# A change to a kernel

A Trainium2 kernel in raw Bass. Each change is traced through the code before it is run; then its result is given, and at the end why.

## The inputs

From the reference program:

~~~python
kernel_name = 'mk_gnn_resnorm_d2_gnn_r8_3a8b81'
~~~

The reference program's inputs, by name, type and shape:

~~~text
x: float32 [1250, 512]
src: int32 [21250]
dst: int32 [21250]
edge_attr_20: float32 [21250, 20]
edge_attr_3: float32 [21250, 3]
edge_weight: float32 [21250]
L0_gnn_Ws_self: float32 [3, 512, 512]
L0_gnn_Ws_neigh: float32 [3, 512, 512]
L0_gnn_bs: float32 [3, 512]
L1_gnn_W_in2f_s: float32 [128, 128]
L1_gnn_W_in2f_v: float32 [128, 128]
L1_gnn_Wf1: float32 [20, 128]
L1_gnn_bf1: float32 [128]
L1_gnn_Wf2: float32 [128, 768]
L1_gnn_bf2: float32 [768]
L1_gnn_W1_s: float32 [256, 128]
L1_gnn_W1_v: float32 [256, 128]
L1_gnn_W2_s: float32 [128, 128]
L1_gnn_W2_v: float32 [128, 128]
~~~

## The kernel

This version passes the check below. Parts that the changes do not touch are left out, as marked.

~~~python
from contextlib import ExitStack
import concourse.bass as bass
from concourse import mybir
F32 = mybir.dt.float32
F32R = mybir.dt.float32r
BF16 = mybir.dt.bfloat16
I32 = mybir.dt.int32
I16 = mybir.dt.int16
ALU = mybir.AluOpType
ACT = mybir.ActivationFunctionType
AX = mybir.AxisListType
P = 128
LN_EPS = 1e-5
PI = 3.141592653589793
Y0 = (1.0 / (4.0 * PI)) ** 0.5
Y1 = (3.0 / (4.0 * PI)) ** 0.5
REC = 32
C_ONE, C_CUT, C_DIR, C_DST, C_OWN = 20, 21, 22, 25, 26
NF = C_ONE + 1
M_SCALED, M_SA, M_SB, M_VA, M_ALL = 0, 1, 2, 3, 6
N_SUMS = 8
def plan(n_nodes, n_edges):
    nb = -(-n_nodes // P)
    gt = 4
    gsz = gt * P
    groups = (n_edges + nb * (gsz - 1)) // gsz
    groups += 1 - groups % 2
    ep = max(k for k in range(1, P + 1) if n_edges % k == 0)
    return nb, gt, gsz, groups, ep, n_edges // ep
def over_groups(engine, groups, body):
    body(0, 0)
    body(1, 1)
    with engine.Fori(0, (groups - 5) // 2, 1) as i:
        body(2 * i + 2, 0)
        body(2 * i + 3, 1)
    body(groups - 3, 0)
    body(groups - 2, 1)
    body(groups - 1, 0)
def gnn_resnorm(nc, x, src, dst, edge_f, edge_r, edge_w, ws_self, ws_neigh, bs,
                w_in_s, w_in_v, wf1, bf1, w_f2, bf2, w1_s, w1_v, w2_s, w2_v, out):
    N, D = x.shape
    E = src.shape[0]
    LAYERS = ws_self.shape[0]
    C = w_in_s.shape[0]
    K = D // P
    NB, GT, GSZ, G, EP, ET = plan(N, E)
    T = G * GT
    NP = NB * P
    TAIL = N - (NB - 1) * P
    SH = GSZ.bit_length() - 1
    SLICES = [(s, min(s + 512, NP)) for s in range(0, NP, 512)]
    ST = 5
    assert C == P and D == 4 * P and ET % (2 * ST) == 0 and GSZ == 1 << SH and LAYERS == 3
    slots = nc.dram_tensor("edge_slots", (P * T, REC), F32, kind="Internal").ap()
    table = nc.dram_tensor("node_rows", (NP, D), F32, kind="Internal").ap()
    with ExitStack() as ctx:
        def sb(name, shape, dt=F32):
            return ctx.enter_context(nc.sbuf_tensor(name, shape, dt))
        def sem(name):
            return ctx.enter_context(nc.semaphore(name))
        def at(offset, name, shape, dt=F32):
            return nc.alloc_sbuf_tensor_at(name, shape, dt, offset=offset)
        ps = ctx.enter_context(nc.psum_tensor("ps", [P, 8, 512], F32))
        psf = ps[:, :, :].rearrange("p b n -> p (b n)")
        bias = sb("bias", [P, D])
        WIN = sb("WIN", [P, 2, P])
        WF1 = sb("WF1", [P, P], F32R)
        wf1_raw = sb("wf1_raw", [P, P])
        x_in = sb("x_in", [P, 4, D])
        tmp = sb("tmp", [P, 2, 2, D])
# ... lines 71 to 97 left out
        R_AT = -(-nc.sbuf_base // 64) * 64
        R_HT = R_AT + 4 * NB * NP
        R_G = R_HT + 8 * K * NP
        R_WS = R_G + 8 * NB * D
        R_WN = R_WS + 8 * K * D
        R_RAW = R_WN + 8 * K * D
        assert R_RAW + 4 * K * D + 4 * ET <= nc.sbuf_usable_end, (R_RAW + 4 * K * D + 4 * ET, nc.sbuf_usable_end)
        AT = at(R_AT, "AT", [P, NB * NP])
        AT_r = at(R_AT, "AT_r", [P, NB, NP], F32R)
        HT = at(R_HT, "HT", [P, 2, K, NP], F32R)
        GN = at(R_G, "GN", [P, 2, NB, D], F32R)
# ... lines 109 to 135 left out
        SHARE = T // 2
        share = at(R_WS, "share", [P, SHARE * REC])
        oh_dst = at(R_WN, "oh_dst", [P, 4, NP], BF16)
        oh_own = at(R_WN + 8 * NP, "oh_own", [P, 4, P], BF16)
        deg_part = at(R_WN, "deg_part", [P, NP])[:, :]
        NC = 1024
        counts_sb = x_in[:, :, :].rearrange("p u n -> p (u n)")
        X = at(R_WN, "X", [P, NB, D])
        XT = at(R_HT + 4 * K * NP, "XT", [P, K, NP])
        TAB = at(R_AT + 4 * K * NP, "TAB", [P, K, NP])
        NA = N_SUMS * P
        agg = at(R_AT, "agg", [P, NB * NA])
        o = R_AT + 4 * NB * NA
        WF = at(o, "WF", [P, 2, 4, P], F32R)
        W1 = at(o + 4096, "W1", [P, 2, 2, P])
# ... lines 151 to 156 left out
        wf2 = at(o + 3072, "wf2_scaled", [P, 4, P])
        wf1_part = at(o + 5120, "wf1_part", [P, 2, P], F32R)
        rows = at(R_WS, "rows", [P, 2, GT, D])
        o = R_HT
        hid = at(o, "hid", [P, 2, 2, GSZ], F32R)
        o += 16 * GSZ
        h_full = at(o, "h_full", [P, GSZ])[:, :]
        o += 4 * GSZ
        f_t = at(o, "f_t", [P, GSZ], F32R)[:, :]
        o += 4 * GSZ
        h_exp, h_ln = (at(o + 4 * GSZ * i, f"hid_{i}", [P, GSZ])[:, :] for i in range(2))
        o += 8 * GSZ
        h_abs = tmp[:, 0, 0, :]
        rec_f = at(o, "rec_f", [P, GT, 4, 32])
        o += 4 * GT * P
        rec_hi = at(o, "rec_hi", [P, GT, NF], F32R)
        o += -(-4 * GT * NF // 64) * 64
        assert o <= R_HT + 4 * K * NP
        vb = at(o, "vb", [P, 4, 3, P])
        vb_hi = at(o + 48 * P, "vb_hi", [P, 4, 3, P], F32R)
        vb_lo = at(o + 96 * P, "vb_lo", [P, 4, 3, P], F32R)
        o += 144 * P
        hot = at(o, "hot", [P, 4, P], F32R)
        o += 16 * P
        dots = x_in[:, :, 0:3 * P].rearrange("p u (i f) -> p u i f", i=3)
        msg = at(R_G + 4 * T * REC, "msg", [P, 4, M_ALL, P])
        assert 4 * T * REC + 16 * M_ALL * P <= 8 * NB * D
        assert o <= R_G
        agg_t = at(R_HT, "agg_t", [P, 2, 8, P])
        sv = at(R_HT + 8192, "sv", [P, 2, 4, P])
        s_tmp = at(R_HT + 12288, "s_tmp", [P, 2, 3, P])
        s = {name: sem(name) for name in (
            "edges_loaded", "x_loaded_0", "x_loaded_1", "x_loaded_2", "x_loaded_3", "weights_loaded",
            "edge_weights_loaded", "raw_loaded", "bias_loaded", "w_hi", "w_split", "pads_written",
            "consts_made", "zeroed", "sort_step", "counts_ready", "blocks_known", "totals_ready", "edge_copied", "norm_sq",
            "norm_ready", "staged", "scattered_0", "scattered_1", "rec_loaded", "rec_split",
            "one_hots", "tile_summed", "block_added", "counts_copied", "counts_added", "deg_part", "deg_ready", "inv_ready",
            "max_ready", "max_turned", "many_ready", "at_ready", "h_turned", "ht_hi", "ht_done", "g_ready", "g_hi",
            "g_done", "dense_ready", "dense_step", "h_ready", "z_ready", "x_turned", "xt_copied", "var_ready", "std_ready", "x1_ready", "table_ready", "table_copied",
            "table_written", "prep", "staged_f", "f_turned", "ft_copied", "hid_ready",
            "hid_abs", "hid_exp", "hid_ln", "hid_done", "w_ready", "msg_ready", "dot_step", "dot_begun", "act_turns", "hid_full", "hid_hi", "vb_hi", "vb_lo", "rec_hi",
            "va_ready", "edges_summed", "agg_added", "agg_zeroed", "idx_copied",
            "turns", "agg_turned", "agg_copied", "s_ready", "s_step", "v_copied", "sv_ready", "o_ready",
            "z_step", "out_ready", "written")}
        gathered = [[sem(f"gathered_{h}_{k}") for k in range(GT)] for h in range(2)]
        block = ctx.enter_context(nc.Block())
        def atleast(eng, semaphore, value):
            if not isinstance(value, int) or value > 0:
                eng.wait_ge(semaphore, value)
        class Chain:
            def __init__(self, eng, semaphore):
                self.eng, self.semaphore, self.n = eng, semaphore, 0
            def __call__(self, instruction):
                instruction.then_inc(self.semaphore, 1)
                self.n += 1
                self.eng.wait_ge(self.semaphore, self.n)
        PREPARED = 15
        SORTED = 24
        HALVES = ET // ST
        @block.sync
        def _(sp):
            sp.dma_start(dst_i, dst.rearrange("(p t) -> p t", p=EP)).then_inc(s["edges_loaded"], 16)
            sp.dma_start(src_i, src.rearrange("(p t) -> p t", p=EP)).then_inc(s["edges_loaded"], 16)
            sp.dma_start(r_raw, edge_r.rearrange("(p t) c -> p (t c)", p=EP)).then_inc(s["edges_loaded"], 16)
            sp.dma_start(w_raw, edge_w.rearrange("(p t) -> p t", p=EP)).then_inc(s["edges_loaded"], 16)
            sp.dma_start(f_raw, edge_f.rearrange("(p t) c -> p (t c)", p=EP)).then_inc(s["edges_loaded"], 16)
            sp.dma_start(raw[:, :, :], ws_neigh[0, :, :].rearrange("(k p) n -> p k n", p=P)).then_inc(s["raw_loaded"], 16)
            def load_x(b, load):
                n = P if b < NB - 1 else TAIL
                sp.dma_start(x_in[0:n, load % 4, :], x[b * P:b * P + n, :]).then_inc(s[f"x_loaded_{load % 4}"], 16)
            for b in range(4):
                load_x(b, b)
# ... lines 229 to 233 left out
            sp.wait_ge(s["zeroed"], 3)
            for buf, w in ((WIN[:, 0, :], w_in_s), (WIN[:, 1, :], w_in_v), *((wf1_raw[q:q + NF - 1, :], wf1) for q in range(0, P, 32)),
                           *((wf1_raw[q + NF - 1:q + NF, :], bf1.rearrange("(a f) -> a f", a=1))
                             for q in range(0, P, 32))):
                sp.dma_start(buf, w).then_inc(s["weights_loaded"], 16)
# ... lines 239 to 262 left out
            for buf, w in ((rec[:, :], slot_rows), (wf2_raw[:, :], w_f2),
                           (W1[:, 0, :, :], w1_s.rearrange("(f u) c -> f u c", u=2)),
                           (W1[:, 1, :, :], w1_v.rearrange("(f u) c -> f u c", u=2)),
                           (W2[:, 0, :], w2_s), (W2[:, 1, :], w2_v)):
                sp.dma_start(buf, w).then_inc(s["edge_weights_loaded"], 16)
            sp.wait_ge(s["z_ready"], NB)
            sp.dma_start(bf_raw, bf2[0:4 * P].rearrange("(a f) -> a f", a=1).to_broadcast([3, 4 * P])
                         ).then_inc(s["edge_weights_loaded"], 16)
            for b in range(NB):
                sp.wait_ge(s["table_copied"], b + 1)
                sp.dma_start(table[b * P:(b + 1) * P, :],
                             TAB[:, :, b * P:(b + 1) * P]).then_inc(s["table_written"], 16)
            for b in range(NB):
                n = P if b < NB - 1 else TAIL
# ... lines 277 to 280 left out
        def _(pool):
# ... lines 282 to 294 left out
            pool.iota(iota_g[:, :, :], pattern=[[1, G], [0, NB]], base=0, channel_multiplier=0,
                      allow_small_or_imprecise_dtypes=True).then_inc(s["consts_made"], 1)
            pool.iota(iota_n[:, :], pattern=[[1, NP]], base=0, channel_multiplier=0).then_inc(s["consts_made"], 1)
            pool.wait_ge(s["pads_written"], 64)
            with pool.Fori(0, HALVES // 2, 1) as i:
                for h in range(2):
                    pool.wait_ge(s["staged"], 4 * i + 2 * h + 2)
                    pool.sem_inc(s["turns"], 1)
                    for k in range(ST):
                        pool.indirect_dma_start(
                            out=slots[:, :], out_offset=bass.IndirectOffsetOnAxis(ap=stage_idx[:, h, k:k + 1], axis=0),
                            in_=stage[:, h, k, :], in_offset=None).then_inc(s[f"scattered_{h}"], 16)
            pool.wait_ge(s["blocks_known"], 1)
            pool.wait_ge(s["prep"], 1)
            def add_counts(g, h):
                pool.wait_ge(s["counts_copied"], g + 1)
                atleast(pool, s["counts_added"], g)
                pool.sem_inc(s["turns"], 1)
                b = nc.gpsimd.value_load(group_block[0:1, bass.ds(g, 1)], min_val=0, max_val=NB - 1)
                a = AT[:, bass.ds(b * NP, NC)]
                pool.tensor_tensor(a, a, counts_sb[:, h * NC:(h + 1) * NC], ALU.add).then_inc(s["counts_added"], 1)
            over_groups(pool, G, add_counts)
            pool.wait_ge(s["rec_split"], 5)
            pool.wait_ge(s["table_written"], 16 * NB)
            def copy_index(g, h):
                atleast(pool, s["msg_ready"], 16 * (g - 1))
                pool.tensor_copy(gather_idx[:, h, :], dst_idx[:, bass.ds(g * GT, GT)]).then_inc(s["idx_copied"], 1)
                pool.wait_ge(s["idx_copied"], g + 1)
                pool.sem_inc(s["turns"], 1)
            def gather(h, k):
                pool.indirect_dma_start(
                    out=rows[:, h, k, :], out_offset=None, in_=table[:, :],
                    in_offset=bass.IndirectOffsetOnAxis(ap=gather_idx[:, h, k:k + 1], axis=0),
                ).then_inc(gathered[h][k], 16)
            def edge_group(g, h):
# ... lines 330 to 332 left out
                for k in range(GT):
# ... lines 334 to 336 left out
                    if k == 1 and left >= 2:
                        pool.wait_ge(s["rec_hi"], 2 * (g + 2) + 1)
                        split_features(g + 2)
                    pool.wait_ge(s["vb_hi"], n + 1)
                    atleast(pool, s["edges_summed"], n - 3)
                    pool.tensor_tensor(vb_lo[:, k, :, :], vb[:, k, :, :], vb_hi[:, k, :, :].bitcast(F32),
                                       ALU.subtract).then_inc(s["vb_lo"], 1)
                    if k == 1 and left >= 1:
                        split_hidden(g + 1, 1 - h)
            def split_features(g):
                pool.tensor_tensor(rec_f[:, :, 2:4, 0:NF],
                                   rec[:, bass.ds(g * GT * REC, GT * REC)].rearrange("p (k u c) -> p k u c", u=1, c=REC)
                                   [:, :, :, 0:NF].to_broadcast([P, GT, 2, NF]),
                                   rec_hi[:, :, :].rearrange("p k (u c) -> p k u c", u=1).bitcast(F32)
                                   .to_broadcast([P, GT, 2, NF]), ALU.subtract).then_inc(s["staged_f"], 1)
            def split_hidden(g, h):
                pool.wait_ge(s["hid_hi"], g + 1)
                pool.tensor_tensor(hid[:, h, 1, :], h_full, hid[:, h, 0, :].bitcast(F32), ALU.subtract
                                   ).then_inc(s["hid_done"], 1)
            copy_index(0, 0)
            for k in range(GT):
                gather(0, k)
            pool.wait_ge(s["prep"], PREPARED)
            for g in range(2):
                pool.wait_ge(s["rec_hi"], 2 * g + 1)
                split_features(g)
            split_hidden(0, 0)
            over_groups(pool, G, edge_group)
        @block.scalar
        def _(act):
            act.preload_act_table_set("natural_log_exp_and_others")
            er = E_rec.rearrange("p (t c) -> p t c", c=REC)
            act.wait_ge(s["edges_loaded"], 80)
            act.activation(er[:, :, C_DST], dst_i, ACT.Copy).then_inc(s["edge_copied"], 1)
            act.activation(er[:, :, C_CUT], w_raw, ACT.Copy).then_inc(s["edge_copied"], 1)
            act.activation(er[:, :, 0:20], f_raw.rearrange("p (t c) -> p t c", c=20), ACT.Copy).then_inc(s["edge_copied"], 1)
            act.wait_ge(s["norm_sq"], 1)
            act.activation(norm[:, 0:ET], norm[:, ET:2 * ET], ACT.Sqrt).then_inc(s["norm_ready"], 1)
            act.preload_act_table_set("natural_log_exp_and_others")
            def w_hi(w, n):
                act.wait_ge(s["raw_loaded"], 16 * (n + 1))
                act.activation(w[:, 0, :, :], raw[:, :, :], ACT.Copy).then_inc(s["w_hi"], 1)
            def ht_hi(b, done):
                act.wait_ge(s["h_turned"], done + 1)
                act.activation(HT[:, 0, :, b * P:(b + 1) * P], ps[:, b % 2, :].rearrange("p (k n) -> p k n", k=K),
                               ACT.Copy).then_inc(s["ht_hi"], 1)
            def g_hi(b, done):
                act.wait_ge(s["g_ready"], done + 1)
                act.activation(GN[:, 0, b, :], ps[:, 2 + b % 2, :], ACT.Copy).then_inc(s["g_hi"], 1)
            w_hi(Wn, 0)
            act.wait_ge(s["sort_step"], SORTED)
# ... lines 388 to 390 left out
            def copy_counts(g, h):
                act.wait_ge(s["tile_summed"], GT * (g + 1))
                atleast(act, s["counts_added"], g - 1)
                act.activation(counts_sb[:, h * NC:(h + 1) * NC], psf[:, 1536 * h:1536 * h + NC], ACT.Copy
                               ).then_inc(s["counts_copied"], 1)
            act.wait_ge(s["rec_split"], 5)
# ... lines 397 to 399 left out
            with act.Fori(0, LAYERS - 1, 1) as i:
                w_hi(Wn, 2 * i + 2)
                for b in range(NB):
                    act.wait_ge(s["dense_step"], 2 * NB * i + 2 * b + 2)
                    act.activation(tmp[:, b % 2, 0, :], tmp[:, b % 2, 1, :], ACT.Relu).then_inc(s["h_ready"], 1)
                    if b >= 1:
                        ht_hi(b - 1, NB * i + NB + b - 1)
                ht_hi(NB - 1, NB * i + 2 * NB - 1)
                w_hi(Ws, 2 * i + 3)
                for b in range(NB):
                    g_hi(b, NB * i + NB + b)
            act.wait_ge(s["var_ready"], 1)
            act.activation(rstd[:, 1, :], rstd[:, 0, :], ACT.Sqrt).then_inc(s["std_ready"], 1)
            act.preload_act_table_set("natural_log_exp_and_others")
            for b in range(NB + 1):
                if b < NB:
                    act.wait_ge(s["x_turned"], b + 1)
                    act.activation(XT[:, :, b * P:(b + 1) * P], ps[:, b % 2, :].rearrange("p (k n) -> p k n", k=K),
                                   ACT.Copy).then_inc(s["xt_copied"], 1)
                if b >= 1:
                    act.wait_ge(s["table_ready"], b)
                    act.activation(TAB[:, :, (b - 1) * P:b * P],
                                   ps[:, 2 + (b - 1) % 2, :].rearrange("p (k n) -> p k n", k=K), ACT.Copy
                                   ).then_inc(s["table_copied"], 1)
            def stage_features(g):
                atleast(act, s["f_turned"], g)
                atleast(act, s["staged_f"], g)
                act.activation(rec_hi[:, :, :],
                               rec[:, bass.ds(g * GT * REC, GT * REC)].rearrange("p (k c) -> p k c", c=REC)[:, :, 0:NF],
                               ACT.Copy).then_inc(s["rec_hi"], 1)
                act.wait_ge(s["rec_hi"], 2 * g + 1)
                act.activation(rec_f[:, :, 0:2, 0:NF], rec_hi[:, :, :].rearrange("p k (u c) -> p k u c", u=1)
                               .bitcast(F32).to_broadcast([P, GT, 2, NF]), ACT.Copy).then_inc(s["rec_hi"], 1)
            def copy_features(g):
                act.wait_ge(s["f_turned"], g + 1)
                atleast(act, s["hid_ready"], g)
                act.activation(f_t, ps[:, 0, :], ACT.Copy).then_inc(s["ft_copied"], 1)
            def hid_1(g):
                act.wait_ge(s["hid_ready"], g + 1)
                act.activation(h_abs, ps[:, 1, :], ACT.Abs).then_inc(s["hid_abs"], 1)
                act.wait_ge(s["hid_abs"], g + 1)
                act.activation(h_exp, h_abs, ACT.Exp, scale=-1.0).then_inc(s["hid_exp"], 1)
            def hid_2(g):
                act.wait_ge(s["hid_exp"], g + 1)
                act.activation(h_ln, h_exp, ACT.Ln, bias=half[:, :], scale=0.5).then_inc(s["hid_ln"], 1)
            def hid_hi(g, h):
                act.wait_ge(s["hid_full"], g + 1)
                atleast(act, s["w_ready"], GT * (g - 1))
                act.activation(hid[:, h, 0, :], h_full, ACT.Copy).then_inc(s["hid_hi"], 1)
            def gathered_all(g, h):
                return 16 * (g // 2 + 1) if isinstance(g, int) else 8 * g + (16 if h == 0 else 8)
            def begin_dot(g, h, k):
                n = g * GT + k
                act.wait_ge(gathered[h][k], gathered_all(g, h))
                act.sem_inc(s["act_turns"], 1)
                act.activation(dots[:, k, 0, :], rows[:, h, k, P:2 * P], ACT.Copy,
                               scale=rec[:, bass.ds(n * REC + C_DIR, 1)]).then_inc(s["dot_begun"], 1)
            def direct(g, h, k):
                n = g * GT + k
                act.wait_ge(s["msg_ready"], 4 * n + 2)
                act.activation(vb_hi[:, k, :, :], vb[:, k, :, :], ACT.Copy).then_inc(s["vb_hi"], 1)
                for i in range(3):
                    act.activation(msg[:, k, M_VA + i, :], msg[:, k, M_SCALED, :], ACT.Copy,
                                   scale=rec[:, bass.ds(n * REC + C_DIR + i, 1)]).then_inc(s["va_ready"], 1)
            def group(g, h):
                left = G - 1 - g if isinstance(g, int) else G
# ... lines 466 to 469 left out
                if left >= 2:
                    stage_features(g + 2)
                direct(g, h, 1)
                begin_dot(g, h, 3)
# ... lines 474 to 476 left out
                if left >= 1:
                    begin_dot(g + 1, 1 - h, 0)
                if left >= 2:
                    copy_features(g + 2)
                direct(g, h, 3)
                if left >= 1:
                    begin_dot(g + 1, 1 - h, 1)
                if left >= 2:
                    hid_1(g + 2)
            act.wait_ge(s["prep"], PREPARED)
            stage_features(0)
            copy_features(0)
            stage_features(1)
            hid_1(0)
            hid_2(0)
            hid_hi(0, 0)
            copy_features(1)
            hid_1(1)
            begin_dot(0, 0, 0)
            begin_dot(0, 0, 1)
            over_groups(act, G, group)
            def copy_agg(b):
                act.wait_ge(s["agg_turned"], b + 1)
                if b >= 2:
                    act.wait_ge(s["s_ready"], b - 1)
                for u in range(2):
                    act.activation(agg_t[:, b % 2, 4 * u:4 * u + 4, :],
                                   ps[:, u, :].rearrange("p (m n) -> p m n", m=4), ACT.Copy).then_inc(s["agg_copied"], 1)
            copy_agg(0)
            for b in range(NB):
# ... lines 507 to 512 left out
                pb = ps[:, 2 + b % 2, :].rearrange("p (m n) -> p m n", m=4)
                act.activation(s_tmp[:, b % 2, 0, :], pb[:, 0, :], ACT.Abs).then_inc(s["s_step"], 1)
                act.activation(sv[:, b % 2, 1:4, :], pb[:, 1:4, :], ACT.Copy).then_inc(s["v_copied"], 1)
                act.wait_ge(s["s_step"], 3 * b + 1)
                act.activation(s_tmp[:, b % 2, 1, :], s_tmp[:, b % 2, 0, :], ACT.Exp, scale=-1.0).then_inc(s["s_step"], 1)
                act.wait_ge(s["s_step"], 3 * b + 2)
                act.activation(s_tmp[:, b % 2, 2, :], s_tmp[:, b % 2, 1, :], ACT.Ln, bias=half[:, :], scale=0.5
                               ).then_inc(s["s_step"], 1)
            act.wait_ge(s["var_ready"], 2)
            act.activation(rstd[:, 1, :], rstd[:, 0, :], ACT.Sqrt).then_inc(s["std_ready"], 1)
        @block.vector
        def _(dve):
# ... lines 525 to 527 left out
            v.memset(pads[:, :].rearrange("p (t c) -> p t c", c=REC)[:, :, C_OWN], -1.0).then_inc(s["zeroed"], 1)
            v.memset(wf1_raw[:, :], 0.0).then_inc(s["zeroed"], 1)
            v.memset(ones[:, :], 1.0).then_inc(s["zeroed"], 1)
            v.memset(half[:, :], 0.5).then_inc(s["zeroed"], 1)
# ... lines 532 to 550 left out
            counts = small[0:EP, 0, :]
            v.tensor_tensor(counts, bucket_end[:, 1:NB + 1], bucket_end[:, 0:NB], ALU.subtract).then_inc(s["counts_ready"], 1)
            r3 = lambda a: a.rearrange("p (t c) -> p t c", c=3)
            step(v.tensor_tensor(r_sq, r_raw, r_raw, ALU.mult))
# ... lines 555 to 584 left out
            def w_lo(w, n):
                dve.wait_ge(s["w_hi"], n + 1)
                v.tensor_tensor(w[:, 1, :, :], raw[:, :, :], w[:, 0, :, :].bitcast(F32), ALU.subtract).then_inc(s["w_split"], 1)
            def ht_lo(b, u, done):
                dve.wait_ge(s["ht_hi"], done + 1)
                v.tensor_tensor(HT[:, 1, :, bass.ds(b * P, P)], ps[:, u, :].rearrange("p (k n) -> p k n", k=K),
                                HT[:, 0, :, bass.ds(b * P, P)].bitcast(F32), ALU.subtract).then_inc(s["ht_done"], 1)
            def g_lo(b, u, done):
                dve.wait_ge(s["g_hi"], done + 1)
                v.tensor_tensor(GN[:, 1, bass.ds(b, 1), :], ps[:, 2 + u:3 + u, :],
                                GN[:, 0, bass.ds(b, 1), :].bitcast(F32), ALU.subtract).then_inc(s["g_done"], 1)
            def stage_edges(i, h):
                atleast(dve, s[f"scattered_{h}"], 16 * ST * i)
                v.tensor_copy(stage[:, h, :, :].rearrange("p k c -> p (k c)"),
                              E_rec[:, bass.ds((i * 2 + h) * (ST * REC), ST * REC)]).then_inc(s["staged"], 1)
                v.tensor_copy(stage_idx[:, h, :], row_i[:, bass.ds((i * 2 + h) * ST, ST)]).then_inc(s["staged"], 1)
# ... lines 601 to 618 left out
            dve.wait_ge(s["scattered_1"], 16 * ST * (HALVES // 2))
            v.memset(AT[:, :], 0.0).then_inc(s["prep"], 1)
            sh = share[:, :].rearrange("p (t c) -> p t c", c=REC)
            for i in range(2):
# ... lines 623 to 626 left out
            v.tensor_copy(dst_idx[:, :], dst_f[:, :]).then_inc(s["rec_split"], 1)
            dve.wait_ge(s["prep"], 1)
            w_lo(Ws, 1)
            dve.wait_ge(s["g_ready"], NB)
            def one_hots(g):
                for k in range(GT):
                    t = g * GT + k
                    atleast(dve, s["tile_summed"], t - 3)
                    v.tensor_scalar(oh_dst[:, k % 4, :], iota_n[:, :], dst_f[:, bass.ds(t, 1)], None,
                                    ALU.is_equal).then_inc(s["one_hots"], 1)
                    v.tensor_scalar(oh_own[:, k % 4, :], iota_n[:, 0:P], own_f[:, bass.ds(t, 1)], None,
                                    ALU.is_equal).then_inc(s["one_hots"], 1)
            def add_block(g, h):
                dve.wait_ge(s["tile_summed"], GT * (g + 1))
                atleast(dve, s["block_added"], g)
                b = v.value_load(group_block[0:1, bass.ds(g, 1)], min_val=0, max_val=NB - 1)
                a = AT[:, bass.ds(b * NP + NC, NP - NC)]
                v.tensor_tensor(a, a, psf[:, 1536 * h + NC:1536 * h + NP], ALU.add).then_inc(s["block_added"], 1)
            def count_group(g, h):
                one_hots(g)
                if not (isinstance(g, int) and g == 0):
                    add_block(g - 1, 1 - h)
# ... lines 649 to 668 left out
            def combine(l, b):
                dve.wait_ge(s["bias_loaded"], 16 * l + 16)
                dve.wait_ge(s["dense_ready"], l * NB + b + 1)
                pd = 4 + 2 * (b % 2)
                v.scalar_tensor_tensor(out=tmp[:, b % 2, 0, :], in0=ps[:, pd + 1, :], scalar=inv_deg[:, b:b + 1],
                                       in1=bias[:, :], op0=ALU.mult, op1=ALU.add).then_inc(s["dense_step"], 1)
                dve.wait_ge(s["dense_step"], l * (2 * NB) + 2 * b + 1)
                v.tensor_tensor(tmp[:, b % 2, 1, :], tmp[:, b % 2, 0, :], ps[:, pd, :], ALU.add).then_inc(s["dense_step"], 1)
            dve.wait_ge(s["weights_loaded"], 160)
            c = C ** -0.5
            v.tensor_scalar(WIN[:, :, :], WIN[:, :, :], c, None, ALU.mult).then_inc(s["prep"], 1)
            with v.Fori(0, LAYERS - 1, 1) as i:
                w_lo(Wn, 2 * i + 2)
# ... lines 682 to 691 left out
            for b in range(NB):
# ... lines 693 to 695 left out
                dve.wait_ge(s[f"x_loaded_{load % 4}"], 16 * (load // 4 + 1))
                v.tensor_tensor(X[:, b, :], x_in[:, load % 4, :], tmp[:, b % 2, 1, :], ALU.add).then_inc(s["z_ready"], 1)
                dve.wait_ge(s["z_ready"], b + 1)
                step(v.bn_stats(stats[:, b, :], X[:, b, :]))
                step(v.bn_aggr(mv[:, b, :], stats[:, b, :]))
            v.tensor_scalar(rstd[:, 0, :], mv[:, :, 1], LN_EPS, None, ALU.add).then_inc(s["var_ready"], 1)
            dve.wait_ge(s["std_ready"], 1)
            step(v.reciprocal(rstd[:, 2, :], rstd[:, 1, :]))
            for b in range(NB):
                v.tensor_scalar(X[:, b, :], X[:, b, :], mv[:, b, 0:1], rstd[:, 2, b:b + 1], ALU.subtract, ALU.mult
                                ).then_inc(s["x1_ready"], 1)
            half_agg = NB * NA // 2
            assert half_agg == K * NP
            v.memset(agg[:, 0:half_agg], 0.0).then_inc(s["agg_zeroed"], 1)
            dve.wait_ge(s["edge_weights_loaded"], 16 * 7)
            pair = lambda a, lo: a[:, lo:lo + 2 * P].rearrange("p (f u) -> p u f", u=2)
            k3 = 3.0 ** -0.5
            for j, (lo, u, scale) in enumerate(((2 * P, 0, Y1), (0, 0, Y0), (0, 1, Y1 * k3), (2 * P, 1, Y0))):
                v.tensor_scalar(wf2[:, j, :], pair(wf2_raw, lo)[:, u, :], scale, None, ALU.mult).then_inc(s["prep"], 1)
                step(v.tensor_scalar(bf_perm[:, j, :], pair(bf_raw, lo)[:, u, :], scale, None, ALU.mult))
            bfp = bf_perm.rearrange("p j f -> p (j f)")
            step(v.tensor_copy(bf_part[:, 0, :], bfp))
            step(v.tensor_tensor(bf_rest[:, 0, :], bfp, bf_part[:, 0, :], ALU.subtract))
            step(v.tensor_copy(bf_part[:, 1, :], bf_rest[:, 0, :]))
            step(v.tensor_tensor(bf_rest[:, 1, :], bf_rest[:, 0, :], bf_part[:, 1, :], ALU.subtract))
            step(v.tensor_scalar(bfp, bf_part[:, 0, :], sel3[:, 0:1], None, ALU.mult))
            step(v.scalar_tensor_tensor(out=bf_rest[:, 0, :], in0=bf_part[:, 1, :], scalar=sel3[:, 1:2], in1=bfp,
                                        op0=ALU.mult, op1=ALU.add))
            v.scalar_tensor_tensor(out=bf3[:, :], in0=bf_rest[:, 1, :], scalar=sel3[:, 2:3], in1=bf_rest[:, 0, :],
                                   op0=ALU.mult, op1=ALU.add).then_inc(s["prep"], 1)
            for wt, scale in ((W1[:, :, :, :], (2 * C) ** -0.5), (W2[:, :, :], c)):
                v.tensor_scalar(wt, wt, scale, None, ALU.mult).then_inc(s["prep"], 1)
            dve.wait_ge(s["prep"], 9)
            v.tensor_copy(WF[:, 0, :, :], wf2[:, :, :]).then_inc(s["prep"], 1)
            v.tensor_copy(wf1_part[:, 0, :], wf1_raw[:, :]).then_inc(s["prep"], 1)
            dve.wait_ge(s["prep"], 11)
            v.tensor_tensor(WF[:, 1, :, :], wf2[:, :, :], WF[:, 0, :, :].bitcast(F32), ALU.subtract).then_inc(s["prep"], 1)
            v.tensor_tensor(wf1_part[:, 1, :], wf1_raw[:, :], wf1_part[:, 0, :].bitcast(F32), ALU.subtract
                            ).then_inc(s["prep"], 1)
            dve.wait_ge(s["prep"], 13)
            for q in range(4):
                step(v.tensor_copy(WF1[32 * q:32 * q + 32, :], wf1_part[32 * q:32 * q + 32, q % 2, :].bitcast(F32)))
            dve.wait_ge(s["x1_ready"], NB)
            v.memset(rec_f[:, :, :, :], 0.0).then_inc(s["prep"], 1)
            dve.wait_ge(s["prep"], PREPARED - 1)
            v.sem_inc(s["prep"], 1)
            dve.wait_ge(s["table_written"], 16 * NB)
            v.memset(agg[:, half_agg:], 0.0).then_inc(s["agg_zeroed"], 1)
            dve.wait_ge(s["agg_zeroed"], 2)
            def finish_hidden(g):
                dve.wait_ge(s["hid_ln"], g + 1)
                atleast(dve, s["hid_hi"], g)
                atleast(dve, s["hid_done"], g)
                v.scalar_tensor_tensor(out=h_full, in0=ps[:, 1, :], scalar=0.0, in1=h_ln,
                                       op0=ALU.max, op1=ALU.add).then_inc(s["hid_full"], 1)
            def messages(g, h, k):
                n = g * GT + k
                dve.wait_ge(s["w_ready"], n + 1)
                dve.wait_ge(gathered[h][k], 16 * (g // 2 + 1) if isinstance(g, int) else 8 * g + (16 if h == 0 else 8))
                atleast(dve, s["edges_summed"], n - 3)
                atleast(dve, s["va_ready"], 3 * (n - 3))
                atleast(dve, s["vb_lo"], n - 3)
                w = ps[:, 2 + k % 2, :].rearrange("p (m f) -> p m f", m=4)
# ... lines 759 to 777 left out
            def add_sums(g, h):
                dve.wait_ge(s["edges_summed"], GT * (g + 1))
                atleast(dve, s["agg_added"], g)
                b = v.value_load(group_block[0:1, bass.ds(g, 1)], min_val=0, max_val=NB - 1)
                a = agg[:, bass.ds(b * NA, NA)]
                v.tensor_tensor(a, a, psf[:, (4 + 2 * h) * 512:(6 + 2 * h) * 512], ALU.add).then_inc(s["agg_added"], 1)
            def edge_group(g, h):
                is_first = isinstance(g, int) and g == 0
                is_last = isinstance(g, int) and g == G - 1
                messages(g, h, 0)
                messages(g, h, 1)
                if not is_last:
                    finish_hidden(g + 1)
                messages(g, h, 2)
                if not is_first:
                    add_sums(g - 1, 1 - h)
                messages(g, h, 3)
# ... lines 795 to 797 left out
            def softplus(b):
                dve.wait_ge(s["s_step"], 3 * b + 3)
                dve.wait_ge(s["v_copied"], b + 1)
                if b >= 2:
                    dve.wait_ge(s["o_ready"], b - 1)
                v.scalar_tensor_tensor(out=sv[:, b % 2, 0, :], in0=ps[:, 2 + b % 2, 0:P], scalar=0.0,
                                       in1=s_tmp[:, b % 2, 2, :], op0=ALU.max, op1=ALU.add).then_inc(s["sv_ready"], 1)
            def residual(b):
                dve.wait_ge(s["o_ready"], b + 1)
                po = ps[:, 4 + b % 2, :]
                n = b * 4
                v.tensor_tensor(X[:, b, 0:P], X[:, b, 0:P], po[:, 0:P], ALU.add).then_inc(s["z_step"], 1)
                xv = X[:, b, P:].rearrange("p (f i) -> p i f", i=3)
                v.tensor_tensor(xv, xv, po[:, P:].rearrange("p (i f) -> p i f", i=3), ALU.add).then_inc(s["z_step"], 1)
                dve.wait_ge(s["z_step"], n + 2)
                v.bn_stats(stats[:, b, :], X[:, b, :]).then_inc(s["z_step"], 1)
                dve.wait_ge(s["z_step"], n + 3)
                v.bn_aggr(mv[:, b, :], stats[:, b, :]).then_inc(s["z_step"], 1)
# ... lines 816 to 828 left out
        def _(pe):
# ... lines 830 to 836 left out
            def turn(source, b, ready):
                for f, a in enumerate(source):
                    last = nc.tensor.transpose(ps[:, b % 2, f * P:(f + 1) * P], a, ident[:, :])
                last.then_inc(s[ready], 1)
            split = ((0, 0), (0, 1), (1, 0))
            def rows_times(bank, b, w):
                for j, (x_part, w_part) in enumerate(split):
                    for f in range(K):
                        last = mm(ps[:, bank, :], HT[:, x_part, f, b * P:(b + 1) * P], w[:, w_part, f, :],
                                  start=(j == 0 and f == 0), stop=(j == 2 and f == K - 1))
                return last
            def times_neighbours(b, done):
                pe.wait_ge(s["ht_done"], done + 1)
                atleast(pe, s["g_done"], done - 1)
                rows_times(2 + b % 2, b, Wn).then_inc(s["g_ready"], 1)
# ... lines 852 to 860 left out
            def count_group(g, h):
                atleast(pe, s["block_added"], g - 1)
                atleast(pe, s["counts_copied"], g - 1)
                for k in range(GT):
                    pe.wait_ge(s["one_hots"], 2 * GT * g + 2 * k + 2)
                    for a, z in SLICES:
                        last = mm(psf[:, 1536 * h + a:1536 * h + z], oh_own[:, k % 4, :], oh_dst[:, k % 4, a:z],
                                  start=(k == 0), stop=(k == GT - 1))
                    last.then_inc(s["tile_summed"], 1)
# ... lines 870 to 881 left out
            def mean_block(bank, b):
                with nc.tensor.If(too_many):
                    for part in range(2):
                        for j in range(NB):
                            mm(ps[:, bank, :], a_t[:, j, b * P:(b + 1) * P], GN[:, part, j, :].bitcast(F32),
                               start=(part == 0 and j == 0), stop=(part == 1 and j == NB - 1))
                with nc.tensor.Else():
                    for part in range(2):
                        for j in range(NB):
                            mm(ps[:, bank, :], AT_r[:, j, b * P:(b + 1) * P], GN[:, part, j, :],
                               start=(part == 0 and j == 0), stop=(part == 1 and j == NB - 1))
            def dense_block(l, b):
                pe.wait_ge(s["dense_step"], l * (2 * NB) + (2 * b - 2 if b >= 2 else 0))
                mean_block(5 + 2 * (b % 2), b)
                rows_times(4 + 2 * (b % 2), b, Ws).then_inc(s["dense_ready"], 1)
            pe.wait_ge(s["w_split"], 2)
            with pe.Fori(0, LAYERS - 1, 1) as i:
                def turn_relu(b):
                    pe.wait_ge(s["h_ready"], NB * i + b + 1)
                    pe.wait_ge(s["ht_done"], NB * i + NB + b - 1)
                    turn([tmp[:, b % 2, 0, f * P:(f + 1) * P] for f in range(K)], b, "h_turned")
# ... lines 903 to 914 left out
            for b in range(NB):
                dense_block(LAYERS - 1, b)
            pe.wait_ge(s["prep"], 2)
            for b in range(NB + 1):
                if b < NB:
                    pe.wait_ge(s["x1_ready"], b + 1)
                    atleast(pe, s["xt_copied"], b - 1)
                    turn([X[:, b, 0:P]] + [X[:, b, P + i:D:3] for i in range(3)], b, "x_turned")
                if b >= 1:
                    q = b - 1
                    pe.wait_ge(s["xt_copied"], q + 1)
                    atleast(pe, s["table_copied"], q - 1)
                    for f in range(K):
                        last = mm(ps[:, 2 + q % 2, f * P:(f + 1) * P], XT[:, f, q * P:(q + 1) * P],
                                  WIN[:, min(f, 1), :], start=True, stop=True)
                    last.then_inc(s["table_ready"], 1)
            def turn_features(g):
                pe.wait_ge(s["rec_hi"], 2 * g + 2)
                pe.wait_ge(s["staged_f"], g + 1)
                atleast(pe, s["ft_copied"], g)
                for k in range(GT):
                    last = nc.tensor.transpose(ps[:, 0, k * P:(k + 1) * P],
                                               rec_f[:, k, :, :].rearrange("p u c -> p (u c)"), ident[:, :])
                last.then_inc(s["f_turned"], 1)
            def hidden(g):
                pe.wait_ge(s["ft_copied"], g + 1)
                atleast(pe, s["hid_full"], g)
                mm(ps[:, 1, :], WF1[:, :], f_t, start=True, stop=True).then_inc(s["hid_ready"], 1)
            def weights(g, h, k):
                if k == 0:
                    pe.wait_ge(s["hid_done"], g + 1)
                mm(ps[:, 2 + k % 2, :], ones3[:, :], bf3[:, :], start=True, stop=False)
                for j, (h_part, w_part) in enumerate(split):
                    last = mm(ps[:, 2 + k % 2, :], hid[:, h, h_part, k * P:(k + 1) * P], WF[:, w_part, :, :],
                              start=False, stop=(j == 2))
                last.then_inc(s["w_ready"], 1)
            def sums(g, h, k):
                n = g * GT + k
                pe.wait_ge(s["va_ready"], 3 * n + 3)
                if k == 0:
                    atleast(pe, s["agg_added"], g - 1)
                first, last_k = k == 0, k == GT - 1
                bank = 4 + 2 * h
                own = hot[:, k, :]
                mm(ps[:, bank, :], own.bitcast(F32), msg[:, k, 1:5, :], start=first, stop=last_k)
                mm(ps[:, bank + 1, 0:P], own.bitcast(F32), msg[:, k, 5, :], start=first, stop=last_k,
                   skip_group_check=True)
                mm(ps[:, bank + 1, P:], own, vb_hi[:, k, :, :], start=False, stop=False, skip_group_check=True)
                pe.wait_ge(s["vb_lo"], n + 1)
                mm(ps[:, bank + 1, P:], own, vb_lo[:, k, :, :], start=False, stop=last_k,
                   skip_group_check=True).then_inc(s["edges_summed"], 1)
            def edge_group(g, h):
                left = G - 1 - g if isinstance(g, int) else G
                for k in range(GT):
                    if k == 2 and left >= 2:
                        turn_features(g + 2)
                    if k == 3 and left >= 2:
                        hidden(g + 2)
                    pe.wait_ge(s["msg_ready"], 4 * (g * GT + k) + 4)
                    if k + 2 < GT:
                        weights(g, h, k + 2)
                    elif left >= 1:
                        weights(g + 1, 1 - h, k + 2 - GT)
                    if k >= 1:
                        sums(g, h, k - 1)
                    elif not (isinstance(g, int) and g == 0):
                        sums(g - 1, 1 - h, GT - 1)
            pe.wait_ge(s["table_copied"], NB)
            pe.wait_ge(s["prep"], PREPARED)
            turn_features(0)
            hidden(0)
            turn_features(1)
            weights(0, 0, 0)
            weights(0, 0, 1)
            hidden(1)
            over_groups(pe, G, edge_group)
            sums(G - 1, (G - 1) % 2, GT - 1)
            pe.wait_ge(s["agg_added"], G)
            ag = agg[:, :].rearrange("p (b m f) -> p b m f", b=NB, m=8)
            def turn_agg(b):
                if b >= 1:
                    pe.wait_ge(s["agg_copied"], 2 * b)
                for m in range(8):
                    last = nc.tensor.transpose(ps[:, m // 4, (m % 4) * P:(m % 4 + 1) * P], ag[:, b, m, :], ident[:, :])
                last.then_inc(s["agg_turned"], 1)
            def mix(b):
                pe.wait_ge(s["agg_copied"], 2 * b + 2)
                if b >= 2:
                    pe.wait_ge(s["sv_ready"], b - 1)
                a = agg_t[:, b % 2, :, :]
                pb = ps[:, 2 + b % 2, :]
                mm(pb[:, 0:P], W1[:, 0, 0, :], a[:, 0, :], start=True, stop=False)
                mm(pb[:, 0:P], W1[:, 0, 1, :], a[:, 1, :], start=False, stop=True)
                mm(pb[:, P:], W1[:, 1, 0, :], a[:, 2:5, :], start=True, stop=False)
                mm(pb[:, P:], W1[:, 1, 1, :], a[:, 5:8, :], start=False, stop=True).then_inc(s["s_ready"], 1)
            def project(b):
                pe.wait_ge(s["sv_ready"], b + 1)
                if b >= 2:
                    pe.wait_ge(s["z_step"], 4 * (b - 1))
                for m in range(4):
                    last = mm(ps[:, 4 + b % 2, m * P:(m + 1) * P], sv[:, b % 2, m, :], W2[:, min(m, 1), :],
                              start=True, stop=True)
                last.then_inc(s["o_ready"], 1)
# ... lines 1018 to 1025 left out
INS = ("x", "src", "dst", "edge_attr_20", "edge_attr_3", "edge_weight",
# ... lines 1027 to 1029 left out
def kernel(**inputs):
# ... lines 1031 to 1035 left out
    for name in INS:
        a = np.ascontiguousarray(inputs[name])
        arrays[f"in_{name}"] = a
        args.append(nc.dram_tensor(f"in_{name}", a.shape, mybir.dt.from_np(a.dtype), kind="ExternalInput").ap())
    shape = inputs["x"].shape
    out = nc.dram_tensor("out", shape, F32, kind="ExternalOutput").ap()
# ... lines 1042 to 1045 left out
~~~

## The check

Each version is built for the chip and then run in the instruction-level simulator with its race detector on. The run must end, and the outputs must be finite and agree with the reference within bounds. A version can fail by a data race, a semaphore race, a deadlock, NaN or inf, wrong values, a read of memory that it has not written, or a refusal by the build. The simulator fills memory that was never written with NaN and refuses most reads of bytes that still belong to an earlier tile.

## Change 1, to the kernel above

~~~diff
--- before.py
+++ after.py
@@ -166,7 +166,7 @@
         o += 4 * GSZ
         h_exp, h_ln = (at(o + 4 * GSZ * i, f"hid_{i}", [P, GSZ])[:, :] for i in range(2))
         o += 8 * GSZ
-        h_abs = tmp[:, 0, 0, :]
+        h_abs = x_in[:, :, 3 * P:]
         rec_f = at(o, "rec_f", [P, GT, 4, 32])
         o += 4 * GT * P
         rec_hi = at(o, "rec_hi", [P, GT, NF], F32R)
@@ -195,7 +195,7 @@
             "g_done", "dense_ready", "dense_step", "h_ready", "z_ready", "x_turned", "xt_copied", "var_ready", "std_ready", "x1_ready", "table_ready", "table_copied",
             "table_written", "prep", "staged_f", "f_turned", "ft_copied", "hid_ready",
             "hid_abs", "hid_exp", "hid_ln", "hid_done", "w_ready", "msg_ready", "dot_step", "dot_begun", "act_turns", "hid_full", "hid_hi", "vb_hi", "vb_lo", "rec_hi",
-            "va_ready", "edges_summed", "agg_added", "agg_zeroed", "idx_copied",
+            "va_ready", "edges_summed", "agg_added", "agg_zeroed", "filter_prep", "idx_copied",
             "turns", "agg_turned", "agg_copied", "s_ready", "s_step", "v_copied", "sv_ready", "o_ready",
             "z_step", "out_ready", "written")}
         gathered = [[sem(f"gathered_{h}_{k}") for k in range(GT)] for h in range(2)]
@@ -210,7 +210,7 @@
                 instruction.then_inc(self.semaphore, 1)
                 self.n += 1
                 self.eng.wait_ge(self.semaphore, self.n)
-        PREPARED = 15
+        PREPARED = 11
         SORTED = 24
         HALVES = ET // ST
         @block.sync
@@ -315,7 +315,6 @@
                 pool.tensor_tensor(a, a, counts_sb[:, h * NC:(h + 1) * NC], ALU.add).then_inc(s["counts_added"], 1)
             over_groups(pool, G, add_counts)
             pool.wait_ge(s["rec_split"], 5)
-            pool.wait_ge(s["table_written"], 16 * NB)
             def copy_index(g, h):
                 atleast(pool, s["msg_ready"], 16 * (g - 1))
                 pool.tensor_copy(gather_idx[:, h, :], dst_idx[:, bass.ds(g * GT, GT)]).then_inc(s["idx_copied"], 1)
@@ -353,13 +352,15 @@
                 pool.wait_ge(s["hid_hi"], g + 1)
                 pool.tensor_tensor(hid[:, h, 1, :], h_full, hid[:, h, 0, :].bitcast(F32), ALU.subtract
                                    ).then_inc(s["hid_done"], 1)
+            pool.wait_ge(s["rec_hi"], 1)
+            split_features(0)
             copy_index(0, 0)
+            pool.wait_ge(s["table_written"], 16 * NB)
             for k in range(GT):
                 gather(0, k)
-            pool.wait_ge(s["prep"], PREPARED)
-            for g in range(2):
-                pool.wait_ge(s["rec_hi"], 2 * g + 1)
-                split_features(g)
+                if k == 1:
+                    pool.wait_ge(s["rec_hi"], 3)
+                    split_features(1)
             split_hidden(0, 0)
             over_groups(pool, G, edge_group)
         @block.scalar
@@ -411,16 +412,6 @@
             act.wait_ge(s["var_ready"], 1)
             act.activation(rstd[:, 1, :], rstd[:, 0, :], ACT.Sqrt).then_inc(s["std_ready"], 1)
             act.preload_act_table_set("natural_log_exp_and_others")
-            for b in range(NB + 1):
-                if b < NB:
-                    act.wait_ge(s["x_turned"], b + 1)
-                    act.activation(XT[:, :, b * P:(b + 1) * P], ps[:, b % 2, :].rearrange("p (k n) -> p k n", k=K),
-                                   ACT.Copy).then_inc(s["xt_copied"], 1)
-                if b >= 1:
-                    act.wait_ge(s["table_ready"], b)
-                    act.activation(TAB[:, :, (b - 1) * P:b * P],
-                                   ps[:, 2 + (b - 1) % 2, :].rearrange("p (k n) -> p k n", k=K), ACT.Copy
-                                   ).then_inc(s["table_copied"], 1)
             def stage_features(g):
                 atleast(act, s["f_turned"], g)
                 atleast(act, s["staged_f"], g)
@@ -430,15 +421,29 @@
                 act.wait_ge(s["rec_hi"], 2 * g + 1)
                 act.activation(rec_f[:, :, 0:2, 0:NF], rec_hi[:, :, :].rearrange("p k (u c) -> p k u c", u=1)
                                .bitcast(F32).to_broadcast([P, GT, 2, NF]), ACT.Copy).then_inc(s["rec_hi"], 1)
+            for b in range(NB + 1):
+                if b < NB:
+                    act.wait_ge(s["x_turned"], b + 1)
+                    act.activation(XT[:, :, b * P:(b + 1) * P], ps[:, b % 2, :].rearrange("p (k n) -> p k n", k=K),
+                                   ACT.Copy).then_inc(s["xt_copied"], 1)
+                if b == NB:
+                    act.wait_ge(s["edge_weights_loaded"], 16 * 7)
+                    act.wait_ge(s["filter_prep"], 7)
+                    stage_features(0)
+                if b >= 1:
+                    act.wait_ge(s["table_ready"], b)
+                    act.activation(TAB[:, :, (b - 1) * P:b * P],
+                                   ps[:, 2 + (b - 1) % 2, :].rearrange("p (k n) -> p k n", k=K), ACT.Copy
+                                   ).then_inc(s["table_copied"], 1)
             def copy_features(g):
                 act.wait_ge(s["f_turned"], g + 1)
                 atleast(act, s["hid_ready"], g)
                 act.activation(f_t, ps[:, 0, :], ACT.Copy).then_inc(s["ft_copied"], 1)
             def hid_1(g):
                 act.wait_ge(s["hid_ready"], g + 1)
-                act.activation(h_abs, ps[:, 1, :], ACT.Abs).then_inc(s["hid_abs"], 1)
+                act.activation(h_abs, ps[:, 1, :].rearrange("p (u f) -> p u f", f=P), ACT.Abs).then_inc(s["hid_abs"], 1)
                 act.wait_ge(s["hid_abs"], g + 1)
-                act.activation(h_exp, h_abs, ACT.Exp, scale=-1.0).then_inc(s["hid_exp"], 1)
+                act.activation(h_exp.rearrange("p (u f) -> p u f", f=P), h_abs, ACT.Exp, scale=-1.0).then_inc(s["hid_exp"], 1)
             def hid_2(g):
                 act.wait_ge(s["hid_exp"], g + 1)
                 act.activation(h_ln, h_exp, ACT.Ln, bias=half[:, :], scale=0.5).then_inc(s["hid_ln"], 1)
@@ -483,17 +488,15 @@
                     begin_dot(g + 1, 1 - h, 1)
                 if left >= 2:
                     hid_1(g + 2)
-            act.wait_ge(s["prep"], PREPARED)
-            stage_features(0)
             copy_features(0)
             stage_features(1)
             hid_1(0)
             hid_2(0)
             hid_hi(0, 0)
             copy_features(1)
-            hid_1(1)
             begin_dot(0, 0, 0)
             begin_dot(0, 0, 1)
+            hid_1(1)
             over_groups(act, G, group)
             def copy_agg(b):
                 act.wait_ge(s["agg_turned"], b + 1)
@@ -704,9 +707,15 @@
             for b in range(NB):
                 v.tensor_scalar(X[:, b, :], X[:, b, :], mv[:, b, 0:1], rstd[:, 2, b:b + 1], ALU.subtract, ALU.mult
                                 ).then_inc(s["x1_ready"], 1)
-            half_agg = NB * NA // 2
-            assert half_agg == K * NP
-            v.memset(agg[:, 0:half_agg], 0.0).then_inc(s["agg_zeroed"], 1)
+            v.memset(rec_f[:, :, :, :], 0.0).then_inc(s["filter_prep"], 1)
+            v.tensor_copy(wf1_part[:, 0, :], wf1_raw[:, :]).then_inc(s["filter_prep"], 1)
+            dve.wait_ge(s["filter_prep"], 2)
+            v.tensor_tensor(wf1_part[:, 1, :], wf1_raw[:, :], wf1_part[:, 0, :].bitcast(F32), ALU.subtract
+                            ).then_inc(s["filter_prep"], 1)
+            dve.wait_ge(s["filter_prep"], 3)
+            for q in range(4):
+                v.tensor_copy(WF1[32 * q:32 * q + 32, :], wf1_part[32 * q:32 * q + 32, q % 2, :].bitcast(F32)
+                              ).then_inc(s["filter_prep"], 1)
             dve.wait_ge(s["edge_weights_loaded"], 16 * 7)
             pair = lambda a, lo: a[:, lo:lo + 2 * P].rearrange("p (f u) -> p u f", u=2)
             k3 = 3.0 ** -0.5
@@ -727,21 +736,15 @@
                 v.tensor_scalar(wt, wt, scale, None, ALU.mult).then_inc(s["prep"], 1)
             dve.wait_ge(s["prep"], 9)
             v.tensor_copy(WF[:, 0, :, :], wf2[:, :, :]).then_inc(s["prep"], 1)
-            v.tensor_copy(wf1_part[:, 0, :], wf1_raw[:, :]).then_inc(s["prep"], 1)
-            dve.wait_ge(s["prep"], 11)
+            dve.wait_ge(s["prep"], 10)
             v.tensor_tensor(WF[:, 1, :, :], wf2[:, :, :], WF[:, 0, :, :].bitcast(F32), ALU.subtract).then_inc(s["prep"], 1)
-            v.tensor_tensor(wf1_part[:, 1, :], wf1_raw[:, :], wf1_part[:, 0, :].bitcast(F32), ALU.subtract
-                            ).then_inc(s["prep"], 1)
-            dve.wait_ge(s["prep"], 13)
-            for q in range(4):
-                step(v.tensor_copy(WF1[32 * q:32 * q + 32, :], wf1_part[32 * q:32 * q + 32, q % 2, :].bitcast(F32)))
-            dve.wait_ge(s["x1_ready"], NB)
-            v.memset(rec_f[:, :, :, :], 0.0).then_inc(s["prep"], 1)
-            dve.wait_ge(s["prep"], PREPARED - 1)
-            v.sem_inc(s["prep"], 1)
+            half_agg = NB * NA // 2
+            assert half_agg == K * NP
+            v.memset(agg[:, 0:half_agg], 0.0).then_inc(s["agg_zeroed"], 1)
             dve.wait_ge(s["table_written"], 16 * NB)
             v.memset(agg[:, half_agg:], 0.0).then_inc(s["agg_zeroed"], 1)
             dve.wait_ge(s["agg_zeroed"], 2)
+            dve.wait_ge(s["x1_ready"], NB)
             def finish_hidden(g):
                 dve.wait_ge(s["hid_ln"], g + 1)
                 atleast(dve, s["hid_hi"], g)
@@ -980,13 +983,14 @@
                     elif not (isinstance(g, int) and g == 0):
                         sums(g - 1, 1 - h, GT - 1)
             pe.wait_ge(s["table_copied"], NB)
-            pe.wait_ge(s["prep"], PREPARED)
+            pe.wait_ge(s["filter_prep"], 7)
             turn_features(0)
             hidden(0)
             turn_features(1)
+            hidden(1)
+            pe.wait_ge(s["prep"], PREPARED)
             weights(0, 0, 0)
             weights(0, 0, 1)
-            hidden(1)
             over_groups(pe, G, edge_group)
             sums(G - 1, (G - 1) % 2, GT - 1)
             pe.wait_ge(s["agg_added"], G)
~~~

### Trace

1. Hunks in order.
 - `h_abs` moves from `tmp[:, 0, 0, :]` to `x_in[:, :, 3 * P:]`, shape [P, 4, 128].
 - A semaphore `filter_prep` is added; `PREPARED` goes from 15 to 11.
 - Pool: the `table_written` wait moves below `copy_index(0, 0)`. `split_features(0)` goes ahead of it, `split_features(1)` goes between gathers 1 and 2, and the `prep` wait is removed.
 - ACT: the XT/TAB loop moves below `stage_features`, and at `b == NB` waits on `edge_weights_loaded` and `filter_prep` and runs `stage_features(0)`. `hid_1` is reshaped, the `prep` wait is removed, and `hid_1(1)` goes after two `begin_dot` calls.
 - DVE: the `rec_f` memset, `wf1_part` and `WF1` move to the front and count on `filter_prep`. The first `agg` memset moves later, as does the `x1_ready` wait.
 - PE: waits `filter_prep` 7, runs `hidden(1)` before `weights`, and waits `prep` afterwards.

2. Count of `prep`. AT memset 1, WIN 2, four `wf2` 3 to 6, `bf3` 7, W1 and W2 8 and 9, `WF[:, 0]` 10, `WF[:, 1]` 11. The waits at 9 and 10 are reachable and `PREPARED = 11` is the final value. PE's only other wait is 2 and Pool's is 1. The increments printed are all from DVE.

3. Count of `filter_prep`. Memset 1, copy 2, wait 2, subtract 3, wait 3, four WF1 copies 4 to 7. ACT and PE wait for 7. `wf1_raw` needs the ten loads (2 + 4 + 4), 160, and DVE has already waited `weights_loaded` 160. The four WF1 copies lose their `step` waits, but they write disjoint partitions 32q to 32q+31, so none depends on another.

4. Does the early `rec_f` memset hit live HT data? With K = 4, HT part 0 is R_HT to R_HT + 16·NP. It is read by PE's `rows_times`, whose last trip increments `dense_ready`. DVE waits `dense_ready` to l·NB+b+1 in `combine`, and the results feed `z_ready` and the x1 pass before the memset. XT begins at R_HT + 4·K·NP, and `assert o <= R_HT + 4 * K * NP` directly after `rec_hi` keeps `hid`, `f_t`, `h_exp`, `rec_f` and `rec_hi` below it. So staging while PE still reads XT touches other bytes.

5. Does `stage_features(0)` read `rec` before it is loaded? The loop issues six DMAs and `bf_raw` is the seventh; ACT waits 16·7 = 112, the full sum. Pool's `split_features(0)` waits `rec_hi` 1, which follows that wait, so the order is carried through. The memset precedes ACT's and Pool's `rec_f` writes by the same chain.

6. Could the wait at `b == NB` deadlock with SP? ACT holds the last TAB copy until 112 and `filter_prep` 7. SP issues all seven loads before its `table_copied` waits, and `bf_raw` needs only `z_ready` NB. DVE reaches `filter_prep` 7 with only `std_ready` 1, which ACT gave earlier. The remaining TAB copy then runs and `table_written` follows.

7. First trips across engines.
 - ACT: `rec_hi` 1, 2.
 - Pool: `staged_f` 1.
 - PE: `table_copied` NB, then `turn_features(0)` with `rec_hi` 2 and `staged_f` 1, so `f_turned` 1.
 - ACT: `ft_copied` 1, then `stage_features(1)` with `f_turned` 1 and `staged_f` 1, so `rec_hi` 3, 4.
 - PE: `hid_ready` 1.
 - Pool: after gathers 0 and 1 (which need `table_written`) passes `rec_hi` 3, `staged_f` 2, then gathers 2 and 3.
 - PE: `turn_features(1)`, `f_turned` 2.
 - ACT: `hid_1(0)`, `hid_2(0)`, `hid_ln` 1.
 - DVE: `finish_hidden(0)`, whose call must lie in the unprinted lines of the setup, gives `hid_full` 1.
 - ACT: `hid_hi` 1, `copy_features(1)`, `ft_copied` 2.
 - PE: `hidden(1)` with `ft_copied` 2 and `hid_full` 1.
 - Pool: `hid_done` 1; PE: `weights`.
 - ACT: `begin_dot` needs only gathers 0 and 1, then `hid_1(1)` needs `hid_ready` 2.
 No cycle appears.

8. Buffer reuse in that sequence. `split_features(1)` overwrites `rec_f` slots 2:4 after `rec_hi` 3, whose instruction waited `f_turned` 1. `copy_features(1)` overwrites `f_t` after `hid_ready` 1. `hidden(1)` overwrites bank 1 after `hid_full` 1; ACT's Abs read of that bank precedes `hid_ln` 1, on which `hid_full` depends. Bank 0 is rewritten by `turn_features(1)` after `ft_copied` 1. Banks 2 and 3 are free by `table_copied` NB. No bank has two engines in it at once here.

9. The new `h_abs`. `ps[:, 1, :]` with f = P gives [P, 4, 128], and `x_in[:, :, 384:512]` has the same shape; `h_exp` is rearranged alike and read flat later. `dots` takes columns 0:384, so the two are disjoint. The last printed reader of `x_in` is the `z_ready` add; ACT waited `var_ready` after it, and the loads were waited by DVE.

10. Does removing ACT's `prep` wait let it write bytes that the bias preparation still uses? ACT's Abs, Exp and Ln for group 0, and `f_t`, may now run while DVE computes `bf_perm`, `bf_part` and `bf_rest`. The declarations of these and of `wf2_raw` lie in lines left out. `bf_raw` waits for `z_ready`, which suggests a buffer freed by the residual add, such as `tmp`; that would fit the departure of `h_abs` from `tmp`. If any lay in `x_in` columns 384:512 there would be a race, but no printed line places it there. The later `begin_dot` and `hid_hi` are behind `hid_full`, which DVE issues after its preparation, its queue being strict FIFO by the Trainium skill.

11. `agg` and TAB. The first half is R_AT to R_AT + 4·K·NP, exactly where TAB starts, so its memset needs no TAB wait. The second half still waits `table_written`. `agg_zeroed` 2 is still awaited before the messages. `WF` and `W1` lie past `agg`.

12. Pool's gathers still wait `table_written` 16·NB and `idx_copied` 1. `copy_index` touches `gather_idx` from `dst_idx`, covered by `rec_split` 5. The first gathers into `rows` half 0 were already ahead of the old `prep` wait, so nothing new overlaps there.

13. Weighing. Every printed semaphore and overlap closes. The riskiest new access is the Abs write into `x_in[:, :, 384:512]` during preparation; against printed users it is closed by `z_ready` through `var_ready` and by the `dots` slice 0:3·P. The residue is the unprinted placement of the bias scratch, which would give a data race. The forecast is a pass.

Verdict before the run: it passes the check (chance of passing: 77 in 100).

### Result

The version passed the check.

## Why change 1 passed

A near version failed with a data race:

~~~text
RaceCondition: Single-core race (core 0)
WRITE(tmp) without proper synchronization with prior op READ(tmp) which is DVE instruction #756, but this WRITE is only synchronized with DVE instructions through #754.
Prior Instruction I-2721 : DVE TensorScalarPtr out=[dt.float32@tmp_set+512:[[2048, 3], [1, 128]]] in=[dt.float32@tmp_set+256:[[2048, 3], [2, 128]], 0.4886025119029199] op0=AluOpType.mult reverse0=False op1=AluOpType.bypass reverse1=False apply_transpose=False is_tensor_scalar_addr=False is_scalar_tensor_tensor=False is_tensor_tensor_scan=False negate_second_output=False  update:S[sort_step]++1
[cut]
~~~

From that version to this one:

~~~diff
--- before.py
+++ after.py
@@ -167,5 +167,5 @@
         h_exp, h_ln = (at(o + 4 * GSZ * i, f"hid_{i}", [P, GSZ])[:, :] for i in range(2))
         o += 8 * GSZ
-        h_abs = tmp[:, 0, 0, :]
+        h_abs = x_in[:, :, 3 * P:]
         rec_f = at(o, "rec_f", [P, GT, 4, 32])
         o += 4 * GT * P
@@ -442,7 +442,7 @@
             def hid_1(g):
                 act.wait_ge(s["hid_ready"], g + 1)
-                act.activation(h_abs, ps[:, 1, :], ACT.Abs).then_inc(s["hid_abs"], 1)
+                act.activation(h_abs, ps[:, 1, :].rearrange("p (u f) -> p u f", f=P), ACT.Abs).then_inc(s["hid_abs"], 1)
                 act.wait_ge(s["hid_abs"], g + 1)
-                act.activation(h_exp, h_abs, ACT.Exp, scale=-1.0).then_inc(s["hid_exp"], 1)
+                act.activation(h_exp.rearrange("p (u f) -> p u f", f=P), h_abs, ACT.Exp, scale=-1.0).then_inc(s["hid_exp"], 1)
             def hid_2(g):
                 act.wait_ge(s["hid_exp"], g + 1)
~~~

The rule comes from the code and the message: ACT may write the hidden layer's scratch only when no other engine still needs those bytes. The change drops ACT's `act.wait_ge(s["prep"], PREPARED)`, so, of DVE's preparation, the Abs of `hid_1(0)` now waits only for `filter_prep` 7, which ACT awaits at `b == NB` and PE awaits ahead of `hid_ready`. DVE only then prepares `wf2` and the `bf2` bias.

With `h_abs = tmp[:, 0, 0, :]` this broke. The prior read in the message takes 128 elements at step 2 from `tmp_set+256` on 3 partitions, times 0.4886 (Y1), and increments `sort_step`. That matches `step(v.tensor_scalar(bf_perm[:, j, :], pair(bf_raw, lo)[:, u, :], scale, ...))` at j = 0, lo = 2 * P = 256, so `bf_raw` lies in `tmp`. The message prints only this prior read. The writer is cut from the message, but the two versions differ only in where `h_abs` lies, and only `hid_1`'s Abs writes it, so the writer is that Abs, ordered behind DVE #754 but not #756; #754 is likely the last WF1 copy.

`h_abs = x_in[:, :, 3 * P:]` removes the overlap. Its columns 384 to 511 lie beyond `dots` (0 to 383). The last printed reader of `x_in`, the `z_ready` add, precedes `var_ready`, on which ACT has waited. In the earlier kernel the `prep` wait at 15, counted after the bias chain, protected `tmp`.

On a chip. No chip run of this version is shown, and a pass in the simulator leaves that open.

The trace in hindsight. The forecast was right. Step 9 decided it: the new `h_abs` is disjoint from `dots` and lies behind `z_ready` and `var_ready`. Step 10 asked the right question about the missing `prep` wait and suspected that `bf_raw` sits in `tmp`; this was a guess over left-out declarations. The near version's message confirms it for `bf_raw` and for the `bf_perm` output at `tmp_set+512`. The pass settles the doubt that bias scratch might lie in the new `x_in` columns, as far as the race detector sees. Step 7 rested on an unprinted call of `finish_hidden(0)`.

To carry over. When an engine's wait on a whole preparation phase is narrowed to part of it, list every buffer that engine writes before its next wait on the rest. Check that none still serves as scratch there, and look for aliases such as a bias staged in `tmp`.
